# Ordering of GpSimd instructions against one another across the attention, layer-norm and expert phases by completion waits

A Trainium2 kernel in raw Bass, reviewed for correctness before it was run.

## The reference

~~~python
import numpy as np
import jax
import jax.numpy as jnp
def _softmax(x, axis=-1):
    return jax.nn.softmax(x, axis=axis)
def _gelu(x):
    return jax.nn.gelu(x, approximate=True)
def _silu(x):
    return jax.nn.silu(x)
def _sigmoid(x):
    return jax.nn.sigmoid(x)
def _layernorm(x, axis=-1, eps=1e-05):
    m = jnp.mean(x, axis=axis, keepdims=True)
    v = jnp.var(x, axis=axis, keepdims=True)
    return (x - m) / jnp.sqrt(v + eps)
def _scatter_add(tgt, idx, src, axis=0):
    return tgt.at[idx].add(src)
def _segment_sum(src, seg, n):
    return jax.ops.segment_sum(src, seg, n)
kernel_name = 'mk_seq_postln_d1_jaxref_r8_0a2040'
def setup_inputs(seed: int=0):
    np.random.seed(seed)
    _w = jnp.asarray
    def _L0_attn_setup():
        import jax, jax.numpy as jnp
        import numpy as np
        N_HEAD = 16
        PAGE_SIZE = 32
        ROPE_THETA = 10000.0
        def _rope_tables(T, D, dtype):
            inv = 1.0 / ROPE_THETA ** (np.arange(0, D, 2, dtype=np.float32) / D)
            ang = np.outer(np.arange(T, dtype=np.float32), inv)
            return (jnp.asarray(np.cos(ang), dtype), jnp.asarray(np.sin(ang), dtype))
        def _apply_rope(x, cos, sin):
            x1 = x[..., 0::2]
            x2 = x[..., 1::2]
            c = cos[None, :, None, :]
            s = sin[None, :, None, :]
            out = jnp.stack([x1 * c - x2 * s, x1 * s + x2 * c], axis=-1)
            return out.reshape(x.shape)
        key = jax.random.key(seed)
        ks = jax.random.split(key, 6)
        B, T, E = (2, 256, 128)
        L = E // 2
        sc = lambda fan: 1.0 / np.sqrt(fan)
        return {'x': jax.random.normal(ks[0], (B, T, E), jnp.float32), 'wq': jax.random.normal(ks[1], (E, E), jnp.float32) * sc(E), 'w_down': jax.random.normal(ks[2], (E, L), jnp.float32) * sc(E), 'wk_up': jax.random.normal(ks[3], (L, E), jnp.float32) * sc(L), 'wv_up': jax.random.normal(ks[4], (L, E), jnp.float32) * sc(L), 'wo': jax.random.normal(ks[5], (E, E), jnp.float32) * sc(E)}
    _L0_attn_in = _L0_attn_setup()
    def _L0_ffn_setup():
        import jax, jax.numpy as jnp
        import numpy as np
        D, H, O, E, TOPK = (128, 512, 128, 8, 2)
        B, S = (4, 128)
        key = jax.random.key(seed)
        ks = jax.random.split(key, 12)
        std = 0.02
        return {'hidden_states': jax.random.normal(ks[0], (B, S, D), dtype=jnp.float32), 'norm_weight': jnp.ones((D,), dtype=jnp.float32), 'router_w': jax.random.normal(ks[1], (E, D), dtype=jnp.float32) * std, 'sw1': jax.random.normal(ks[2], (D, H), dtype=jnp.float32) * (1.0 / np.sqrt(D)), 'sb1': jnp.zeros((H,), dtype=jnp.float32), 'sw2': jax.random.normal(ks[3], (H, O), dtype=jnp.float32) * (1.0 / np.sqrt(H)), 'sb2': jnp.zeros((O,), dtype=jnp.float32), 'ew1': jax.random.normal(ks[4], (E, D, H), dtype=jnp.float32) * (1.0 / np.sqrt(D)), 'eb1': jnp.zeros((E, H), dtype=jnp.float32), 'ew2': jax.random.normal(ks[5], (E, H, O), dtype=jnp.float32) * (1.0 / np.sqrt(H)), 'eb2': jnp.zeros((E, O), dtype=jnp.float32)}
    _L0_ffn_in = _L0_ffn_setup()
    _d = {'L0_attn_x': _L0_attn_in['x'], 'L0_attn_wq': _L0_attn_in['wq'], 'L0_attn_w_down': _L0_attn_in['w_down'], 'L0_attn_wk_up': _L0_attn_in['wk_up'], 'L0_attn_wv_up': _L0_attn_in['wv_up'], 'L0_attn_wo': _L0_attn_in['wo'], 'L0_ffn_norm_weight': _L0_ffn_in['norm_weight'], 'L0_ffn_router_w': _L0_ffn_in['router_w'], 'L0_ffn_sw1': _L0_ffn_in['sw1'], 'L0_ffn_sb1': _L0_ffn_in['sb1'], 'L0_ffn_sw2': _L0_ffn_in['sw2'], 'L0_ffn_sb2': _L0_ffn_in['sb2'], 'L0_ffn_ew1': _L0_ffn_in['ew1'], 'L0_ffn_eb1': _L0_ffn_in['eb1'], 'L0_ffn_ew2': _L0_ffn_in['ew2'], 'L0_ffn_eb2': _L0_ffn_in['eb2']}
    _x0 = _d['L0_attn_x']
    _d['L0_attn_x'] = jax.random.normal(jax.random.fold_in(jax.random.key(seed), 1), (8, 512, 128), dtype=_x0.dtype)
    del _x0
    return _d
def reference(L0_attn_x, L0_attn_wq, L0_attn_w_down, L0_attn_wk_up, L0_attn_wv_up, L0_attn_wo, L0_ffn_norm_weight, L0_ffn_router_w, L0_ffn_sw1, L0_ffn_sb1, L0_ffn_sw2, L0_ffn_sb2, L0_ffn_ew1, L0_ffn_eb1, L0_ffn_ew2, L0_ffn_eb2):
    def _L0_attn_ref(x, wq, w_down, wk_up, wv_up, wo):
        import jax, jax.numpy as jnp
        import numpy as np
        N_HEAD = 16
        PAGE_SIZE = 32
        ROPE_THETA = 10000.0
        def _rope_tables(T, D, dtype):
            inv = 1.0 / ROPE_THETA ** (np.arange(0, D, 2, dtype=np.float32) / D)
            ang = np.outer(np.arange(T, dtype=np.float32), inv)
            return (jnp.asarray(np.cos(ang), dtype), jnp.asarray(np.sin(ang), dtype))
        def _apply_rope(x, cos, sin):
            x1 = x[..., 0::2]
            x2 = x[..., 1::2]
            c = cos[None, :, None, :]
            s = sin[None, :, None, :]
            out = jnp.stack([x1 * c - x2 * s, x1 * s + x2 * c], axis=-1)
            return out.reshape(x.shape)
        B, T, E = x.shape
        H = N_HEAD
        D = E // H
        q = (x @ wq).reshape(B, T, H, D)
        lat = x @ w_down
        k = (lat @ wk_up).reshape(B, T, H, D)
        v = (lat @ wv_up).reshape(B, T, H, D)
        cos, sin = _rope_tables(T, D, x.dtype)
        q = _apply_rope(q, cos, sin)
        k = _apply_rope(k, cos, sin)
        scale = 1.0 / jnp.sqrt(jnp.asarray(D, x.dtype))
        scores = jnp.einsum('bqhd,bkhd->bhqk', q, k) * scale
        pages = jnp.arange(T) // PAGE_SIZE
        allowed = pages[None, :] <= pages[:, None]
        scores = jnp.where(allowed[None, None], scores, jnp.finfo(scores.dtype).min)
        attn = jax.nn.softmax(scores, axis=-1)
        out = jnp.einsum('bhqk,bkhd->bqhd', attn, v).reshape(B, T, E)
        return out @ wo
    def _L0_ffn_ref(hidden_states, norm_weight, router_w, sw1, sb1, sw2, sb2, ew1, eb1, ew2, eb2):
        import jax, jax.numpy as jnp
        import numpy as np
        D, H, O, E, TOPK = (128, 512, 128, 8, 2)
        B, S = (4, 128)
        b, s, d = hidden_states.shape
        var = jnp.mean(jnp.square(hidden_states), axis=-1, keepdims=True)
        normed = hidden_states * jax.lax.rsqrt(var + 1e-08) * norm_weight
        shared = jnp.maximum(normed @ sw1 + sb1, 0.0) @ sw2 + sb2
        flat = normed.reshape(-1, d)
        T = flat.shape[0]
        probs = jax.nn.sigmoid(flat @ router_w.T)
        scores, idx = jax.lax.top_k(probs, TOPK)
        w = scores / (jnp.sum(scores, axis=-1, keepdims=True) + 1e-06)
        comb = jnp.zeros((T, E), dtype=flat.dtype)
        comb = comb.at[jnp.arange(T)[:, None], idx].add(w)
        h = jnp.maximum(jnp.einsum('td,edh->teh', flat, ew1) + eb1[None, :, :], 0.0)
        eo = jnp.einsum('teh,eho->teo', h, ew2) + eb2[None, :, :]
        routed = jnp.einsum('teo,te->to', eo, comb)
        return shared + routed.reshape(b, s, -1)
    x = L0_attn_x
    x = _layernorm(x + _L0_attn_ref(x, L0_attn_wq, L0_attn_w_down, L0_attn_wk_up, L0_attn_wv_up, L0_attn_wo), axis=-1)
    x = _layernorm(x + _L0_ffn_ref(x, L0_ffn_norm_weight, L0_ffn_router_w, L0_ffn_sw1, L0_ffn_sb1, L0_ffn_sw2, L0_ffn_sb2, L0_ffn_ew1, L0_ffn_eb1, L0_ffn_ew2, L0_ffn_eb2), axis=-1)
    return x
_drawn_inputs = setup_inputs
def setup_inputs(seed=0):
    import zlib
    import numpy as np
    out = dict(_drawn_inputs(seed))
    spreads = {'L0_ffn_norm_weight': (1.0, 0.2),
     'L0_ffn_sb1': (0.0, 0.1),
     'L0_ffn_sb2': (0.0, 0.1),
     'L0_ffn_eb1': (0.0, 0.1),
     'L0_ffn_eb2': (0.0, 0.1)}
    factors = {}
    for name, (base, spread) in spreads.items():
        noise = np.random.default_rng([zlib.crc32(name.encode()), seed]).standard_normal(out[name].shape)
        drawn = base * np.exp(spread * noise) if base else spread * noise
        out[name] = jnp.asarray(drawn.astype(out[name].dtype))
    for name, factor in factors.items():
        out[name] = (out[name] * factor).astype(out[name].dtype)
    return out
~~~

## The kernel before

This version failed with a data race:

~~~text
RaceCondition: Serialization hazard (Pool instruction with Q7 core 0 writing SBUF partitions 64-79 then Pool instruction with Q7 core 4 writing SBUF partitions 64-79): the earlier instruction is Pool instruction #17 and engine Pool is only synchronized with Pool instructions through #15 when the current instruction issues; two Q7 cores both reading, or both writing, the same 16 SBUF partitions at the same time can corrupt data and hang the Pool engine (seen on trn2 hardware). Make the Pool engine wait for the earlier instruction's completion before it issues the current one.
Earlier instruction:
I-12576 :  PL Memset out=[dt.bfloat16@recycled_set+1581056:[[24576, 3], [1, 4096]]] mode=Const constant=16256  update:S[stack_ones2]++1
Current instruction:
I-12579 :  PL TensorTensor wait:S[spare_free0]>=6 out=[dt.float32@turned_set:[[512, 128], [1, 512]]] in=[dt.float32@turned_set:[[512, 128], [1, 512]], dt.float32@raw_set:[[512, 128], [1, 512]]] op=AluOpType.add  update:S[rope]++1
~~~

Parts that the change does not touch are left out, as marked.

~~~python
from contextlib import ExitStack
import numpy as np
import concourse.bass as bass
from concourse import mybir
F32 = mybir.dt.float32
BF16 = mybir.dt.bfloat16
F32R = mybir.dt.float32r
U32 = mybir.dt.uint32
ACT = mybir.ActivationFunctionType
ALU = mybir.AluOpType
AXIS_X = mybir.AxisListType.X
P = 128
N_HEAD = 16
PAGE = 32
ROPE_THETA = 10000.0
TOPK = 2
LN_EPS = 1e-5
RMS_EPS = 1e-8
TOPK_EPS = 1e-6
HALF = 64
PARTS = 3
TERMS = [(0, 0), (0, 1), (1, 0), (1, 1), (0, 2), (2, 0)]
MASK_BIG = -1.0e38
class Engine:
    def __init__(self, engine):
        self.engine, self.past = engine, {}
    def wait_ge(self, sem, value):
        if value > self.past.get(sem.name, 0):
            self.past[sem.name] = value
            self.engine.wait_ge(sem, value)
def due(starts, step, offset=0):
    return [b for b, first in starts.items() if first + offset == step]
def build(nc, x, wq, w_down, wk_up, wv_up, wo, norm_weight, router_w, sw1, sb1, sw2, sb2,
          ew1, eb1, ew2, eb2, rope_cos, rope_sin, rope_swap, mask_rows, ident_in,
          before_in, prior_in, region_in, thresholds_in, upto_in, tile_index_in, out):
    B, T, E = x.shape
    L = w_down.shape[1]
    D = E // N_HEAD
    NE, _, H = ew1.shape
    assert E == P and D == 8 and T == 512
    QT = T // P
    NT = B * QT
    HT = H // P
    NP = N_HEAD // 2
    GH = 4
    NG = N_HEAD // GH
    PPB = P // PAGE
    N_MASK = QT * (PPB - 1)
    ROW_TERM = PARTS
    ROW_MASK = ROW_TERM + D * len(TERMS)
    assert ROW_MASK + N_MASK <= HALF
    SCALE = 1.0 / float(np.sqrt(D))
    VW = 32
    SLOTS = 10
    LEAD = 6
    NSTACK = 3
    FT = 2 * P
    ROWS = NT * P + FT
    N_TILES = NT * P * TOPK // FT + NE - 1
    MAX_E_TILES = NT * P // FT
    NPROB = 12
    N_SHARED = NT // 2
    N_UNITS = N_TILES + N_SHARED
    NGATHER = 8
    GROUPS = B * NG
    STEPS = (GROUPS + LEAD + 1) * SLOTS
    FIRST = LEAD * SLOTS
    PER_B = NG * SLOTS
    PROJECT = {0: -40, 1: 0, 2: 24} | {b: FIRST + PER_B * (b - 3) for b in range(3, B)}
    MAXIMA = {b: PER_B * (b + 1) for b in range(B)}
    VALUES = {b: PER_B * (b + 1) + 10 for b in range(B)}
    LOADS = {0: -1, 1: 35} | {b: PER_B * b - 20 for b in range(2, B)}
    FINISH = {b: FIRST + PER_B * (b + 1) + 3 for b in range(B)}
    SPLIT = {f: STEPS + 3 * n for n, f in enumerate([*range(1, NE + 1), 0])}
    LAST = STEPS + 60
    P0, PS = 0, (6, 21)
    F0 = 2
    spare = {}
    for step in range(min(PROJECT.values()), LAST):
        if step == 0:
            spare["weights", 0] = len(spare)
        for b in due(MAXIMA, step, 3):
            spare["maxima", b] = len(spare)
        for b in due(VALUES, step):
            spare["values", b] = len(spare)
        for b in due(PROJECT, step, P0):
            spare["xT", b] = len(spare)
        for b in due(PROJECT, step, 3):
            spare["lat", b] = len(spare)
        for s in range(2):
            for b in due(PROJECT, step, PS[s]):
                spare["qk", b, s] = len(spare)
            for b in due(PROJECT, step, PS[s] + 3):
                spare["swap", b, s] = len(spare)
        for j in range(QT):
# ... lines 96 to 108 left out
    with ctx:
        def sb(name, shape, dt=F32, side="left"):
            return ctx.enter_context(nc.sbuf_tensor(name, shape, dt, side=side))
        def sem(name):
            return ctx.enter_context(nc.semaphore(name))
        psum = ctx.enter_context(nc.psum_tensor("psum", [P, 8, 512], F32))
        EXP_BANKS, MAX_BANKS, PV_BANK, MISC_BANKS = (0, 1), (3, 4, 2), 5, (6, 7)
# ... lines 116 to 140 left out
        W = H + HT * E
        Q_WORDS, K_WORDS = NP * T // 2, 2 * NP * T // 2
        S_WORDS = Q_WORDS + K_WORDS
        rec = ExitStack()
        recycled = rec.enter_context(nc.sbuf_tensor("recycled", [P, 2 * S_WORDS], F32, side="right"))
        w_sb = recycled[:, 0:(NE + 1) * W].rearrange("p (f w) -> p f w", w=W)
        FIRST_FFNS = S_WORDS // W
# ... lines 148 to 169 left out
        def asb(name, shape, dt=F32):
            return att.enter_context(nc.sbuf_tensor(name, shape, dt))
# ... lines 172 to 224 left out
        scr_qk = nc.dram_tensor("scr_qk", [B, 2, P, PARTS, T], BF16, kind="Internal").ap()
        xs_dram = nc.dram_tensor("xs_dram", [NE * ROWS + FT, E], F32, kind="Internal").ap()
        ys_dram = nc.dram_tensor("ys_dram", [N_TILES * FT, E], F32, kind="Internal").ap()
        scr_m = nc.dram_tensor("scr_m", [B, PARTS * N_HEAD, T], BF16, kind="Internal").ap()
# ... lines 229 to 233 left out
        s_clear = [sem(f"stack_clear{i}") for i in range(NSTACK)]
        s_ones = [sem(f"stack_ones{i}") for i in range(NSTACK)]
        s_mask = [sem(f"stack_mask{i}") for i in range(NSTACK)]
        s_setup, s_filled = sem("setup"), sem("filled")
        s_cos, s_rope, s_r1, s_mid, s_low = (sem(n) for n in ("cos", "rope", "rest1", "mid", "low"))
        s_high = sem("high")
        s_store = [sem(f"qk_store{s}") for s in range(2)]
# ... lines 241 to 246 left out
        s_pv, s_outT = sem("pv"), sem("outT")
        s_norm, s_added, s_mom, s_rms, s_ln, s_xn = (sem(n) for n in ("norm", "added", "mom", "rms", "ln", "xn"))
        s_xnlo, s_route, s_rows = sem("xn_lo"), sem("route"), sem("rows")
        s_scatter = [sem(f"scatter{i}") for i in range(2)]
        s_whi, s_wlo = sem("w_hi"), sem("w_lo")
# ... lines 252 to 256 left out
        s_hid, s_g, s_ghi = sem("hid"), sem("g"), sem("g_hi")
        s_glo_r, s_glo_s = sem("g_lo_routed"), sem("g_lo_shared")
        s_o, s_yT, s_yturn, s_y = sem("o"), sem("yT"), sem("y_turned"), sem("y")
        s_gather = [sem(f"gather{i}") for i in range(NGATHER)]
        s_comb, s_frstd, s_final, s_out = sem("combined"), sem("f_rstd"), sem("final"), sem("out")
        pe, act, dve, pool, sp = (Engine(e) for e in (nc.tensor, nc.scalar, nc.vector, nc.gpsimd, nc.sync))
        N_CONST = 16 * 7
        N_MASKS = 4
        PLAN_STEPS = 20
        def spare_bank(key):
            return psum[:, MISC_BANKS[spare[key] % 2], :]
        def full(key):
            return s_full[spare[key] % 2], spare[key] // 2 + 1
        def freed(key):
            return s_free[spare[key] % 2], spare[key] // 2 + 1
        def bank_before(key):
            return s_free[spare[key] % 2], spare[key] // 2
        def load_of(b):
            return 16 * 26 * (b // NSTACK + 1)
        PV_AT = {0: 0, 1: 1, 3: 2, 2: 3}
        def probs_at(G, s):
            return (G * SLOTS + s) % NPROB
        def pv_of_slot(G, s):
            return 4 * G + 1 + (0 if s < GH else 2 if s < 2 * GH else 3)
        def exp_plan(g, s):
            if s < GH:
                return [(g * GH + s, 0, 0)]
            if s < 2 * GH:
                return [(g * GH + s - GH, 1, 0), (g * GH + s - GH, 3, 3 * P)]
            return [(g * GH + 2 * (s - 2 * GH) + i, 2, 2 * P * i) for i in range(2)]
        def max_plan(g, s):
            if s < GH:
                return [(g * GH + s, 3, 0)]
            if s < 2 * GH:
                return [(g * GH + s - GH, 2, 0), (g * GH + s - GH, 0, 3 * P)]
            return [(g * GH + 2 * (s - 2 * GH) + i, 1, 2 * P * i) for i in range(2)]
        def scores_at(step):
            M, s = divmod(step, SLOTS)
            return M - LEAD, M, s
        rows_of = lambda dram, first: dram[bass.ds(first, FT), :].rearrange("(j p) e -> p j e", p=P)
        def after_attention(engine):
            engine.wait_ge(*full(("rank", B - 1)))
            engine.wait_ge(*freed(("router", B - 1)))
            engine.wait_ge(s_rows, B)
            engine.wait_ge(s_xnlo, B)
            engine.wait_ge(s_outT, GROUPS)
        def after_split(engine):
# ... lines 304 to 306 left out
        def sync_program():
# ... lines 308 to 318 left out
            def load_stacks(b):
# ... lines 320 to 322 left out
                sp.wait_ge(s_mask[i], 16 * N_MASKS)
                sp.wait_ge(s_ones[i], 2)
                sp.wait_ge(s_zeros, 1)
                for s in range(2):
# ... lines 327 to 362 left out
            for b in range(2, B):
                load_x(b)
            for step in range(PROJECT[0], LAST):
                if step == 0:
                    place_masks(1)
# ... lines 368 to 378 left out
                for s in range(2):
                    for b in due(PROJECT, step, PS[s] + 13):
                        sp.wait_ge(s_low, 2 * b + s + 1)
                        dma(scr_qk[b, s], parts[:, :, :]).then_inc(s_store[s], 16)
                for b in due(LOADS, step):
# ... lines 384 to 392 left out
            for e_ in range(NE):
                first = nc.sync.value_load(region_end[0:1, e_:e_ + 1], min_val=0, max_val=NE * ROWS - FT)
                dma(rows_of(xs_dram, first), zeros[:, :, :]).then_inc(s_pad, 16)
            after_attention(sp)
            def fetch(u):
# ... lines 398 to 419 left out
        def tensor_program():
# ... lines 421 to 447 left out
            def pv(G, kt):
                b, g = divmod(G, NG)
                pe.wait_ge(s_exp, G * SLOTS + {0: GH, 1: 2 * GH, 3: 2 * GH, 2: SLOTS}[kt])
                if kt == 0:
                    pe.wait_ge(s_setup, 1)
                    pe.wait_ge(s_outT, G)
                    pe.wait_ge(*freed(("values", b)))
                at = {0: (0, 0), 1: (GH, 0), 3: (GH, 3 * P)}
                for i in range(GH):
# ... lines 457 to 462 left out
                ins.then_inc(s_pv, 1)
            for step in range(PROJECT[0], LAST):
                X, M, s = scores_at(step)
                if 0 <= X < GROUPS:
# ... lines 467 to 493 left out
                for b in due(VALUES, step):
                    bank = spare_bank(("values", b))
                    pe.wait_ge(*bank_before(("values", b)))
                    pe.wait_ge(*freed(("lat", b)))
                    for j in range(QT):
                        ins = mm(bank[:, j * P:(j + 1) * P], latT[b % NSTACK][:, j * P:(j + 1) * P],
                                 wv_sb[:, :], start=True, stop=True)
                    ins.then_inc(full(("values", b))[0], 1)
                for b in due(PROJECT, step, P0):
                    bank = spare_bank(("xT", b))
                    pe.wait_ge(*bank_before(("xT", b)))
# ... lines 505 to 508 left out
                    ins.then_inc(full(("xT", b))[0], 1)
                for b in due(PROJECT, step, 3):
                    pe.wait_ge(*bank_before(("lat", b)))
                    pe.wait_ge(*freed(("xT", b)))
                    mm(spare_bank(("lat", b))[0:L, :], wdown_sb[:, :], xT[:, :], start=True, stop=True
                       ).then_inc(full(("lat", b))[0], 1)
                for s_ in range(2):
                    for b in due(PROJECT, step, PS[s_]):
                        key = ("qk", b, s_)
                        pe.wait_ge(*bank_before(key))
                        w, src = ((wq_sb[:, :], xT[:, :]), (wk_sb[:, :], latT[b % NSTACK][:, :]))[s_]
                        pe.wait_ge(*freed(("lat", b)))
                        mm(spare_bank(key), w, src, start=True, stop=True).then_inc(full(key)[0], 1)
                    for b in due(PROJECT, step, PS[s_] + 3):
                        key = ("swap", b, s_)
                        pe.wait_ge(*bank_before(key))
# ... lines 525 to 609 left out
            def project_out(u):
                bank = psum[:, 6 + u % 2, :]
                w = w2_cur[u % 2] if u < N_TILES else w_split[:, 0, 1, :, :]
                if u < N_TILES:
                    pe.wait_ge(s_w2, u + 1)
                    pe.wait_ge(s_glo_r, u + 1)
                else:
                    pe.wait_ge(s_glo_s, u - N_TILES + 1)
# ... lines 618 to 634 left out
        def scalar_program():
            activate = nc.scalar.activation
            for step in range(PROJECT[0], LAST):
# ... lines 638 to 647 left out
                if s == 3 and 1 <= X <= GROUPS:
                    G = X - 1
# ... lines 650 to 660 left out
                for b in due(VALUES, step, 1):
                    act.wait_ge(*full(("values", b)))
                    act.wait_ge(s_setup, 1)
                    act.wait_ge(s_pv, 4 * NG * (b - 1))
                    activate(v_aug[b % 2][:, :, :, 0:D],
                             spare_bank(("values", b)).rearrange("p (q h d) -> p q h d", q=QT, d=D), ACT.Copy
                             ).then_inc(freed(("values", b))[0], 1)
                for b in due(PROJECT, step, P0 + 1):
                    act.wait_ge(*full(("xT", b)))
                    if b >= 1:
                        act.wait_ge(*full(("qk", b - 1, 0)))
                    activate(xT[:, :], spare_bank(("xT", b)), ACT.Copy).then_inc(freed(("xT", b))[0], 1)
                for b in due(PROJECT, step, 4):
                    act.wait_ge(*full(("lat", b)))
                    if b >= NSTACK:
                        act.wait_ge(*full(("values", b - NSTACK)))
                    activate(latT[b % NSTACK][:, :], spare_bank(("lat", b))[0:L, :], ACT.Copy
                             ).then_inc(freed(("lat", b))[0], 1)
                for s_ in range(2):
                    for b in due(PROJECT, step, PS[s_] + 1):
                        act.wait_ge(*full(("qk", b, s_)))
                        act.wait_ge(s_low, 2 * b + s_)
                        activate(raw[:, :], spare_bank(("qk", b, s_)), ACT.Copy,
                                 scale=SCALE if s_ == 0 else 1.0).then_inc(freed(("qk", b, s_))[0], 1)
                    for b in due(PROJECT, step, PS[s_] + 8):
                        act.wait_ge(s_rope, 2 * b + s_ + 1)
                        if s_ == 1:
# ... lines 688 to 696 left out
                for b in due(FINISH, step, 28):
                    act.wait_ge(*full(("xnT", b)))
                    act.wait_ge(s_xnlo, b)
                    activate(xnT[:, :], spare_bank(("xnT", b)), ACT.Copy)
                    activate(xnT_hi[:, b * QT:(b + 1) * QT, :].rearrange("p q t -> p (q t)"),
# ... lines 702 to 707 left out
                for f in due(SPLIT, step):
                    act.wait_ge(s_weights, 16 * 2 * (NE + 1))
                    act.wait_ge(s_pv, 4 * GROUPS)
                    act.wait_ge(s_mneg, 4 * B)
                    act.wait_ge(s_low, 2 * B)
                    for s_ in range(2):
                        act.wait_ge(s_store[s_], 16 * B)
# ... lines 715 to 720 left out
            for i in range(-1, N_UNITS + 7):
# ... lines 722 to 726 left out
                if 0 <= i < N_UNITS:
# ... lines 728 to 730 left out
                    for t4 in range(HT):
# ... lines 732 to 735 left out
                        if 2 <= u < N_TILES + 2:
                            act.wait_ge(s_glo_r, u - 1)
                        elif u >= 2:
                            act.wait_ge(s_glo_s, u - N_TILES - 1)
# ... lines 740 to 750 left out
        def vector_program():
# ... lines 752 to 754 left out
            def ones_rows(i):
                dve.wait_ge(s_clear[i], 1)
                for hp in range(2):
                    v.memset(k_stack[i][HALF * hp:HALF * hp + PARTS, hp, :, :], 1.0).then_inc(s_ones[i], 1)
            open_stack(0)
            dve.wait_ge(s_maskin, 16)
            v.tensor_copy(mask_bf[:, :, :], mask_f32[:, :, :]).then_inc(s_mask_bf, 1)
            ones_rows(0)
            v.memset(zeros[:, :, :], 0.0).then_inc(s_zeros, 1)
            for step in range(PROJECT[0], LAST):
                if step == 0:
                    open_stack(1)
# ... lines 767 to 812 left out
                for s_ in range(2):
                    for b in due(PROJECT, step, PS[s_] + 4):
                        dve.wait_ge(*full(("swap", b, s_)))
                        dve.wait_ge(s_low, 2 * b + s_)
                        v.tensor_tensor(turned[:, :], spare_bank(("swap", b, s_)), sin_sb[:, :], ALU.mult
                                        ).then_inc(freed(("swap", b, s_))[0], 1)
                    for b in due(PROJECT, step, PS[s_] + 12):
                        dve.wait_ge(s_r1, 2 * b + s_ + 1)
                        v.tensor_copy(parts[:, 1, :], raw[:, :]).then_inc(s_mid, 1)
                for j in range(QT):
# ... lines 823 to 849 left out
                for k in range(2):
                    for b in due(FINISH, step, 22 + k):
                        dve.wait_ge(s_rms, 6 * b + 6)
                        for j in (2 * k, 2 * k + 1):
                            v.tensor_scalar(x_tok[:, b * QT + j, :], x_tok[:, b * QT + j, :], moments[:, j, 0:1],
# ... lines 855 to 938 left out
                for f in due(SPLIT, step, 1):
                    raw_w = w_sb[:, f, :].rearrange("p (w h) -> p w h", w=2)
                    dve.wait_ge(s_whi, list(SPLIT).index(f) + 1)
                    v.tensor_tensor(w_split[:, f, :, 1, :], raw_w, w_split[:, f, :, 0, :].bitcast(F32),
                                    ALU.subtract).then_inc(s_wlo, 1)
            dve.wait_ge(s_xnlo, B)
            dve.wait_ge(s_outT, GROUPS)
            dve.wait_ge(*freed(("rank", B - 1)))
# ... lines 947 to 956 left out
            dve.wait_ge(s_plan, 4)
            v.tensor_reduce(cum[:, :], cum_all[:, :, :], AXIS_X, ALU.add).then_inc(s_plan, 1)
            per_tile = lambda a: a[:, :].unsqueeze(1).broadcast_to([P, N_TILES, NE])
            dve.wait_ge(s_plan, 5)
            v.tensor_tensor(passed[:, :, :], tile_index[:, :, :], per_tile(cum), ALU.is_ge).then_inc(s_plan, 1)
            dve.wait_ge(s_plan, 6)
            v.tensor_tensor(passed_n[:, :, :], passed[:, :, :], per_tile(n_tiles), ALU.mult).then_inc(s_plan, 1)
            dve.wait_ge(s_plan, 7)
            v.tensor_reduce(t_before[:, :], passed_n[:, :, :], AXIS_X, ALU.add).then_inc(s_plan, 1)
            v.tensor_reduce(t_expert[:, :], passed[:, :, :], AXIS_X, ALU.add).then_inc(s_plan, 1)
            dve.wait_ge(s_plan, 9)
            v.tensor_tensor(t_before[:, :], tile_index[:, :, 0], t_before[:, :], ALU.subtract).then_inc(s_plan, 1)
            v.tensor_scalar(t_row[:, :], t_expert[:, :], float(ROWS), None, ALU.mult).then_inc(s_plan, 1)
            dve.wait_ge(s_plan, 11)
            v.scalar_tensor_tensor(out=t_row[:, :], in0=t_before[:, :], scalar=float(FT), in1=t_row[:, :],
                                   op0=ALU.mult, op1=ALU.add).then_inc(s_plan, 1)
            v.tensor_scalar(table[:, 0, :], t_expert[:, :], float(NE - 1), None, ALU.min).then_inc(s_plan, 1)
            dve.wait_ge(s_plan, 12)
            v.tensor_scalar(table[:, 1, :], t_row[:, :], float(NE * ROWS), None, ALU.min).then_inc(s_table, 1)
            v.tensor_tensor(delta[:, :], cum[:, :], n_tiles[:, :], ALU.subtract).then_inc(s_plan, 1)
            dve.wait_ge(s_plan, 14)
            v.scalar_tensor_tensor(out=delta[:, :], in0=delta[:, :], scalar=float(FT), in1=region[:, :],
                                   op0=ALU.mult, op1=ALU.subtract).then_inc(s_plan, 1)
            dve.wait_ge(s_plan, 15)
            v.tensor_copy(step_[:, :], delta[:, :]).then_inc(s_plan, 1)
            dve.wait_ge(s_plan, 16)
            v.tensor_tensor(step_[:, 1:], delta[:, 1:], delta[:, 0:NE - 1], ALU.subtract).then_inc(s_plan, 1)
            rows_x = row_of[:, :, :].rearrange("p k t -> p (k t)")
            each = lambda a: a[:, :].unsqueeze(1).broadcast_to([P, TOPK * NT, NE])
            dve.wait_ge(s_plan, 17)
            dve.wait_ge(s_rows, B)
            v.tensor_tensor(inside, rows_x.unsqueeze(2).broadcast_to([P, TOPK * NT, NE]), each(region),
                            ALU.is_ge).then_inc(s_plan, 1)
            dve.wait_ge(s_plan, 18)
            v.tensor_tensor(inside, inside, each(step_), ALU.mult).then_inc(s_plan, 1)
            dve.wait_ge(s_plan, 19)
            v.tensor_reduce(shift[:, :], inside, AXIS_X, ALU.add).then_inc(s_plan, 1)
            dve.wait_ge(s_plan, 20)
            v.tensor_tensor(row_y[:, :, :].rearrange("p k t -> p (k t)"), rows_x, shift[:, :], ALU.add
                            ).then_inc(s_rowy, 1)
            dve.wait_ge(s_table, 1)
            dve.wait_ge(s_wlo, NE + 1)
            expert = {}
            def combine(m):
                for i in (2 * m, 2 * m + 1):
                    at = 9 * m + 4 * (i % 2)
                    dve.wait_ge(s_gather[i % NGATHER], 32 * (i // NGATHER + 1))
                    dve.wait_ge(s_y, N_TILES + m + 1)
                    for k in range(TOPK):
                        if k:
                            dve.wait_ge(s_comb, at + 1)
                        v.scalar_tensor_tensor(out=x_tok[:, i, :], in0=gathered[i % NGATHER][:, k, :],
                                               scalar=share[:, k, i:i + 1], in1=x_tok[:, i, :],
                                               op0=ALU.mult, op1=ALU.add).then_inc(s_comb, 1)
                    dve.wait_ge(s_comb, at + 2)
                    v.bn_stats(f_stats[:, i % 2, :], x_tok[:, i, :]).then_inc(s_comb, 1)
                    dve.wait_ge(s_comb, at + 3)
                    v.bn_aggr(f_moments[m % 4][:, i % 2, :], f_stats[:, i % 2, :]).then_inc(s_comb, 1)
                dve.wait_ge(s_comb, 9 * m + 8)
                v.tensor_scalar(f_rstd[m // 2 % 2][:, m % 2 * 2:m % 2 * 2 + 2], f_moments[m % 4][:, :, 1],
                                LN_EPS, None, ALU.add).then_inc(s_comb, 1)
            for i in range(-1, N_UNITS + 7):
                if 0 <= i + 1 < N_TILES:
                    u = i + 1
                    expert[u] = v.value_load(table[0:1, 0, u:u + 1], min_val=0, max_val=NE - 1)
                    dve.wait_ge(s_hid, 2 * (u - 1))
                    v.tensor_copy(w1_cur[u % 2][:, :, :],
                                  w_split[:, bass.ds(expert[u] + 1, 1), 0, :, :].squeeze(1)).then_inc(s_w1, 1)
                if 0 <= i - 1 < N_UNITS:
                    u = i - 1
                    dve.wait_ge(s_g, 2 * u + 2)
                    dve.wait_ge(s_o, u - 1)
                    v.tensor_copy(g_hi[u % 2][:, :, :], g_f[u % 2][:, :, :]).then_inc(s_ghi, 1)
                    if u >= N_TILES:
                        dve.wait_ge(s_ghi, u + 1)
                        v.tensor_tensor(g_lo[u % 2][:, :, :], g_f[u % 2][:, :, :],
                                        g_hi[u % 2][:, :, :].bitcast(F32), ALU.subtract).then_inc(s_glo_s, 1)
                if 0 <= i + 1 < N_TILES:
                    u = i + 1
                    dve.wait_ge(s_xhi, u + 1)
                    dve.wait_ge(s_hid, 2 * (u - 1))
                    v.tensor_tensor(x_lo[u % 2][:, :], psum[:, u % 2, 0:FT], x_hi[u % 2][:, :].bitcast(F32),
                                    ALU.subtract).then_inc(s_xlo, 1)
                if 0 <= i - 3 < N_UNITS:
                    u = i - 3
                    y = psum[:, 6 + u % 2, FT:2 * FT].rearrange("p (j e) -> p j e", j=2)
                    dve.wait_ge(s_yturn, u + 1)
                    if u < N_TILES:
                        dve.wait_ge(s_ys[u % 3], 16 * (u // 3))
                        v.tensor_copy(y_out[u % 3][:, :, :], y).then_inc(s_y, 1)
                    else:
                        pair = slice(2 * (u - N_TILES), 2 * (u - N_TILES) + 2)
                        v.tensor_tensor(x_tok[:, pair, :], y, x_tok[:, pair, :], ALU.add).then_inc(s_y, 1)
                if 0 <= i - 1 < N_TILES:
                    u = i - 1
                    dve.wait_ge(s_o, u - 1)
                    v.tensor_copy(w2_cur[u % 2][:, :, :],
                                  w_split[:, bass.ds(expert[u] + 1, 1), 1, :, :].squeeze(1)).then_inc(s_w2, 1)
                if 0 <= i - 4 - N_TILES < N_SHARED:
                    combine(i - 4 - N_TILES)
                if 0 <= i - 6 - N_TILES < N_SHARED:
                    m = i - 6 - N_TILES
                    dve.wait_ge(s_frstd, m // 2 + 1)
                    for t in (2 * m, 2 * m + 1):
                        at = 2 * (m % 2) + t % 2
                        ins = v.tensor_scalar(x_tok[:, t, :], x_tok[:, t, :], f_moments[m % 4][:, t % 2, 0:1],
                                              f_rstd[m // 2 % 2][:, at:at + 1], ALU.subtract, ALU.mult)
                    ins.then_inc(s_final, 1)
        def gpsimd_program():
            g = nc.gpsimd
            for step in range(PROJECT[0], LAST):
                if step == SLOTS:
                    g.memset(stack_mem[2].bitcast(U32), 0).then_inc(s_clear[2], 1)
                    pool.wait_ge(s_clear[2], 1)
                    for hp in range(2):
                        g.memset(k_stack[2][HALF * hp:HALF * hp + PARTS, hp, :, :], 1.0).then_inc(s_ones[2], 1)
                for s_ in range(2):
                    for b in due(PROJECT, step, PS[s_] + 3):
                        pool.wait_ge(s_low, 2 * b + s_)
                        pool.wait_ge(*full(("swap", b, s_)))
                        g.tensor_tensor(raw[:, :], raw[:, :], cos_sb[:, :], ALU.mult).then_inc(s_cos, 1)
                    for b in due(PROJECT, step, PS[s_] + 5):
                        pool.wait_ge(s_cos, 2 * b + s_ + 1)
                        pool.wait_ge(*freed(("swap", b, s_)))
                        g.tensor_tensor(turned[:, :], turned[:, :], raw[:, :], ALU.add).then_inc(s_rope, 1)
                    for b in due(PROJECT, step, PS[s_] + 9):
                        pool.wait_ge(s_rope, 2 * b + s_ + 1)
                        pool.wait_ge(s_high, 2 * b + s_ + 1)
                        g.tensor_tensor(raw[:, :], turned[:, :], parts[:, 0, :], ALU.subtract).then_inc(s_r1, 1)
                    for b in due(PROJECT, step, PS[s_] + 13):
                        pool.wait_ge(s_r1, 2 * b + s_ + 1)
                        pool.wait_ge(s_mid, 2 * b + s_ + 1)
                        g.tensor_tensor(parts[:, 2, :], raw[:, :], parts[:, 1, :], ALU.subtract).then_inc(s_low, 1)
                for b in due(FINISH, step, 16):
                    var = moments[:, :, 1]
                    pool.wait_ge(s_half, 1)
                    pool.wait_ge(s_mom, 2 * QT * (b + 1))
                    g.tensor_scalar(rstd[:, :], var, LN_EPS, None, ALU.add).then_inc(s_rms, 1)
                    pool.wait_ge(s_rms, 6 * b + 1)
                    g.tensor_tensor(rstd[:, :], rstd[:, :], minus_half[:, :], ALU.pow).then_inc(s_rms, 1)
                    pool.wait_ge(s_rms, 6 * b + 2)
                    g.tensor_tensor(rms[:, :], rstd[:, :], rstd[:, :], ALU.mult).then_inc(s_rms, 1)
                    pool.wait_ge(s_rms, 6 * b + 3)
                    g.tensor_tensor(rms[:, :], rms[:, :], var, ALU.mult).then_inc(s_rms, 1)
                    pool.wait_ge(s_rms, 6 * b + 4)
                    g.tensor_scalar(rms[:, :], rms[:, :], RMS_EPS, None, ALU.add).then_inc(s_rms, 1)
                    pool.wait_ge(s_rms, 6 * b + 5)
                    g.tensor_tensor(rms[:, :], rms[:, :], minus_half[:, :], ALU.pow).then_inc(s_rms, 1)
                for b in due(FINISH, step, 30):
                    flat = lambda a: a[:, b * QT:(b + 1) * QT, :].rearrange("p q t -> p (q t)")
                    pool.wait_ge(*freed(("xnT", b)))
                    g.tensor_tensor(flat(xnT_lo), xnT[:, :], flat(xnT_hi).bitcast(F32), ALU.subtract
                                    ).then_inc(s_xnlo, 1)
                for n in range(TOPK * QT):
                    for b in due(FINISH, step, 42 + 2 * n):
                        j, k = divmod(n, TOPK)
                        pool.wait_ge(s_rows, b + 1)
                        g.indirect_dma_start(
                            xs_dram, bass.IndirectOffsetOnAxis(row_of[:, k, b * QT + j:b * QT + j + 1], 0),
                            xn[b % 2][:, j, :], None).then_inc(s_scatter[b % 2], 16)
            pool.wait_ge(s_wlo, NE + 1)
            def gather(i):
                for k in range(TOPK):
                    g.indirect_dma_start(gathered[i % NGATHER][:, k, :], None, ys_dram,
                                         bass.IndirectOffsetOnAxis(row_y[:, k, i:i + 1], 0)
                                         ).then_inc(s_gather[i % NGATHER], 16)
            for i in range(-1, N_UNITS + 7):
                if 0 <= i - 1 < N_TILES:
                    u = i - 1
                    pool.wait_ge(s_ghi, u + 1)
                    pool.wait_ge(s_o, u - 1)
                    g.tensor_tensor(g_lo[u % 2][:, :, :], g_f[u % 2][:, :, :], g_hi[u % 2][:, :, :].bitcast(F32),
                                    ALU.subtract).then_inc(s_glo_r, 1)
                if i - 3 == N_TILES - 1:
                    pool.wait_ge(s_rowy, 1)
                    for r in range(3):
                        pool.wait_ge(s_ys[r], 16 * len(range(r, N_TILES, 3)))
                    for n in range(NGATHER):
                        gather(n)
                if 0 <= i - 4 - N_TILES < N_SHARED:
                    m = i - 4 - N_TILES
                    for t in (2 * m, 2 * m + 1):
                        if t + NGATHER < NT:
                            pool.wait_ge(s_comb, 9 * m + 4 * (t % 2) + 2)
                            gather(t + NGATHER)
                    if m % 2:
                        pool.wait_ge(s_comb, 9 * m + 9)
                        both = f_rstd[m // 2 % 2]
                        g.tensor_tensor(both[:, :], both[:, :], minus_half[:, 0:4], ALU.pow).then_inc(s_frstd, 1)
        sync_program()
        tensor_program()
        scalar_program()
        vector_program()
        gpsimd_program()
_INS = ["L0_attn_x", "L0_attn_wq", "L0_attn_w_down", "L0_attn_wk_up", "L0_attn_wv_up", "L0_attn_wo",
        "L0_ffn_norm_weight", "L0_ffn_router_w", "L0_ffn_sw1", "L0_ffn_sb1", "L0_ffn_sw2", "L0_ffn_sb2",
        "L0_ffn_ew1", "L0_ffn_eb1", "L0_ffn_ew2", "L0_ffn_eb2"]
def shape_constants(T, E, n_expert, n_token):
    D = E // N_HEAD
    inv = 1.0 / ROPE_THETA ** (np.arange(0, D, 2, dtype=np.float32) / D)
    ang = np.outer(np.arange(T, dtype=np.float32), inv)
    cos, sin = np.cos(ang).astype(np.float32), np.sin(ang).astype(np.float32)
    pair = (np.arange(E) % D) // 2
    sign = np.where(np.arange(E) % 2 == 0, -1.0, 1.0).astype(np.float32)
    rope_cos = np.ascontiguousarray(cos[:, pair].T)
    rope_sin = np.ascontiguousarray((sin[:, pair] * sign).T)
    swap = np.zeros((E, E), np.float32)
    swap[np.arange(E) ^ 1, np.arange(E)] = 1.0
    t = np.arange(T)
    mask_q, mask_k = [], []
    for tile in range(T // P):
        for page in range(1, P // PAGE):
            start = tile * P
            mask_q.append(np.where((t >= start) & (t < start + page * PAGE), MASK_BIG, 0.0))
            mask_k.append(((t >= start + page * PAGE) & (t < start + (page + 1) * PAGE)) * 1.0)
    mask = np.stack([np.stack(mask_q), np.stack(mask_k)]).astype(np.float32)
    e = np.arange(n_expert)
    n_rows = n_token + 2 * P
    wide = lambda a: np.ascontiguousarray(np.broadcast_to(a.astype(np.float32), (P,) + a.shape))
    prior = np.triu(np.ones((P, P), np.float32), 1)
    n_tiles = n_token * TOPK // (2 * P) + n_expert - 1
    thresholds = np.broadcast_to(2 * P * np.arange(n_token // (2 * P)), (n_expert, n_token // (2 * P)))
    tile_index = np.broadcast_to(np.arange(n_tiles)[:, None], (n_tiles, n_expert))
    return [rope_cos, rope_sin, swap, mask, np.eye(P, dtype=np.float32), wide(e[None, :] < e[:, None]),
            prior, wide(e * n_rows), wide(thresholds), wide(e[None, :] <= e[:, None]), wide(tile_index)]
def kernel(**inputs):
    import numpy as _np
    import concourse.bacc as _bacc
    from concourse import mybir as _mybir
    from concourse.bass_utils import run_bass_kernel_spmd as _run
    nc = _bacc.Bacc("TRN2", target_bir_lowering=False, num_devices=1)
    arrays, args = {}, []
    def give(name, a):
        a = _np.ascontiguousarray(a)
        arrays[name] = a
        args.append(nc.dram_tensor(name, a.shape, _mybir.dt.from_np(a.dtype), kind="ExternalInput").ap())
    for name in _INS:
        give(f"in_{name}", inputs[name])
    B, T, E = inputs["L0_attn_x"].shape
    for i, a in enumerate(shape_constants(T, E, inputs["L0_ffn_ew1"].shape[0], B * T)):
        give(f"const_{i}", a)
    args.append(nc.dram_tensor("out", (B, T, E), F32, kind="ExternalOutput").ap())
    build(nc, *args)
    r = _run(nc, [arrays], core_ids=[0])
    return r.results[0]["out"]
~~~

## The change

The change makes the Pool engine wait for its own earlier instructions, so that two Q7 cores are never working on the same 16 partitions at once. The clear of the third attention stack and its ones rows are fenced on both sides with `s_cos`, `s_clear[2]` and `s_ones[2]`. Two helpers, `finish_done` and `project_done`, compute from the step schedule how many layer-norm and rope instructions have already been issued, and wait for those counts wherever the two chains interleave. The expert phase gains the same chaining through `s_xnlo`, `s_glo_r` and `s_frstd`.

~~~diff
--- before.py
+++ after.py
@@ -1063,16 +1063,27 @@
                                               f_rstd[m // 2 % 2][:, at:at + 1], ALU.subtract, ALU.mult)
                     ins.then_inc(s_final, 1)
         def gpsimd_program():
             g = nc.gpsimd
+            def begun(starts, step, offset):
+                return sum(first + offset < step for first in starts.values())
+            def finish_done(step):
+                pool.wait_ge(s_rms, 6 * begun(FINISH, step, 16))
+                pool.wait_ge(s_xnlo, begun(FINISH, step, 30))
+            def project_done(step):
+                pool.wait_ge(s_r1, sum(begun(PROJECT, step, PS[s_] + 9) for s_ in range(2)))
+                pool.wait_ge(s_low, sum(begun(PROJECT, step + 1, PS[s_] + 13) for s_ in range(2)))
             for step in range(PROJECT[0], LAST):
                 if step == SLOTS:
+                    pool.wait_ge(s_cos, 3)
                     g.memset(stack_mem[2].bitcast(U32), 0).then_inc(s_clear[2], 1)
                     pool.wait_ge(s_clear[2], 1)
                     for hp in range(2):
                         g.memset(k_stack[2][HALF * hp:HALF * hp + PARTS, hp, :, :], 1.0).then_inc(s_ones[2], 1)
+                    pool.wait_ge(s_ones[2], 2)
                 for s_ in range(2):
                     for b in due(PROJECT, step, PS[s_] + 3):
+                        finish_done(step)
                         pool.wait_ge(s_low, 2 * b + s_)
                         pool.wait_ge(*full(("swap", b, s_)))
                         g.tensor_tensor(raw[:, :], raw[:, :], cos_sb[:, :], ALU.mult).then_inc(s_cos, 1)
                     for b in due(PROJECT, step, PS[s_] + 5):
@@ -1083,13 +1094,16 @@
                         pool.wait_ge(s_rope, 2 * b + s_ + 1)
                         pool.wait_ge(s_high, 2 * b + s_ + 1)
                         g.tensor_tensor(raw[:, :], turned[:, :], parts[:, 0, :], ALU.subtract).then_inc(s_r1, 1)
                     for b in due(PROJECT, step, PS[s_] + 13):
+                        finish_done(step)
                         pool.wait_ge(s_r1, 2 * b + s_ + 1)
                         pool.wait_ge(s_mid, 2 * b + s_ + 1)
                         g.tensor_tensor(parts[:, 2, :], raw[:, :], parts[:, 1, :], ALU.subtract).then_inc(s_low, 1)
                 for b in due(FINISH, step, 16):
                     var = moments[:, :, 1]
+                    project_done(step)
+                    finish_done(step)
                     pool.wait_ge(s_half, 1)
                     pool.wait_ge(s_mom, 2 * QT * (b + 1))
                     g.tensor_scalar(rstd[:, :], var, LN_EPS, None, ALU.add).then_inc(s_rms, 1)
                     pool.wait_ge(s_rms, 6 * b + 1)
@@ -1104,8 +1118,10 @@
                     g.tensor_tensor(rms[:, :], rms[:, :], minus_half[:, :], ALU.pow).then_inc(s_rms, 1)
                 for b in due(FINISH, step, 30):
                     flat = lambda a: a[:, b * QT:(b + 1) * QT, :].rearrange("p q t -> p (q t)")
                     pool.wait_ge(*freed(("xnT", b)))
+                    project_done(step)
+                    finish_done(step)
                     g.tensor_tensor(flat(xnT_lo), xnT[:, :], flat(xnT_hi).bitcast(F32), ALU.subtract
                                     ).then_inc(s_xnlo, 1)
                 for n in range(TOPK * QT):
                     for b in due(FINISH, step, 42 + 2 * n):
@@ -1114,8 +1130,9 @@
                         g.indirect_dma_start(
                             xs_dram, bass.IndirectOffsetOnAxis(row_of[:, k, b * QT + j:b * QT + j + 1], 0),
                             xn[b % 2][:, j, :], None).then_inc(s_scatter[b % 2], 16)
             pool.wait_ge(s_wlo, NE + 1)
+            pool.wait_ge(s_xnlo, B)
             def gather(i):
                 for k in range(TOPK):
                     g.indirect_dma_start(gathered[i % NGATHER][:, k, :], None, ys_dram,
                                          bass.IndirectOffsetOnAxis(row_y[:, k, i:i + 1], 0)
@@ -1124,8 +1141,9 @@
                 if 0 <= i - 1 < N_TILES:
                     u = i - 1
                     pool.wait_ge(s_ghi, u + 1)
                     pool.wait_ge(s_o, u - 1)
+                    pool.wait_ge(s_glo_r, u)
                     g.tensor_tensor(g_lo[u % 2][:, :, :], g_f[u % 2][:, :, :], g_hi[u % 2][:, :, :].bitcast(F32),
                                     ALU.subtract).then_inc(s_glo_r, 1)
                 if i - 3 == N_TILES - 1:
                     pool.wait_ge(s_rowy, 1)
@@ -1140,8 +1158,10 @@
                             pool.wait_ge(s_comb, 9 * m + 4 * (t % 2) + 2)
                             gather(t + NGATHER)
                     if m % 2:
                         pool.wait_ge(s_comb, 9 * m + 9)
+                        pool.wait_ge(s_glo_r, N_TILES)
+                        pool.wait_ge(s_frstd, m // 2)
                         both = f_rstd[m // 2 % 2]
                         g.tensor_tensor(both[:, :], both[:, :], minus_half[:, 0:4], ALU.pow).then_inc(s_frstd, 1)
         sync_program()
         tensor_program()
~~~

## The check

The check is the build for the chip, then a run in the instruction-level simulator with its race detector on. The run must end, and the outputs must be finite and agree with the reference within bounds. The ways it can end:

A. it passes
B. a data race: two accesses to the same memory (SBUF, PSUM or DRAM) that nothing orders, a PSUM bank conflict among them
C. a semaphore race: a wait that different increments can meet, or an increment or clear that is not ordered with a wait and can change what the wait sees
D. deadlock or hang: instructions wait on each other for ever, whether the build finds the cycle, the simulator stops, or the run times out
E. NaN or inf turns up in an output or on the way
F. wrong values: finite, but they differ from the reference by more than the check allows
G. a read of memory that was never written or still holds another tile's data, or an access out of bounds
H. the build refuses the kernel: no space, an operand or instruction that the hardware rules do not allow, or a check of the builder such as low-precision accumulation
I. the chip stops the program with an error

## The review, before the run

**The reported pair.** The ones memset with `hp = 1` starts at partition 64 and has three rows, so Q7 core 0 writes partitions 64-79. The next rope add covers 128 partitions, and there core 4 writes 64-79. `pool.wait_ge(s_ones[2], 2)` now stands between them. Pool raises that semaphore once per `hp`, so the count is exactly 2.
- In front, the 128-partition clear is still separated by `pool.wait_ge(s_clear[2], 1)`.
- The `hp = 0` memset uses core 0 on partitions 0-15, its usual place.
- Every other Pool compute instruction visible starts at partition 0 with all rows, so core k stays on its own 16 partitions.

**`s_cos >= 3` at step 10.** The multiplies are issued at -40+9 = -31, -40+24 = -16 and 0+9 = 9. Three precede step 10 and the fourth comes at 24, so the wait can be met. The multiply at step 9 needs PE's swap for b=1, which does not use stack 2. No cycle arises. The later rope wait for 3 is dropped by `Engine.past`, which is sound because the engine has already waited.

**Counts in the helpers.** A self-wait hangs only if it asks for more than has been issued.
- FINISH is 103+40b. The `rms` chain runs at 119+40b with six increments, and `xnlo` runs at 133+40b with one.
- `begun` compares strictly, so `finish_done` counts only earlier steps. In the PROJECT blocks this is right, because FINISH blocks come later in the same trip.
- For b>=3, PROJECT is 60+40(b-3), so `low` for s=0 falls at 79, 119, 159 and onwards. It shares steps such as 119 with the `rms` chain. `project_done` uses `step + 1` for `s_low`, and the `low` block comes earlier in the loop body, so that increment is already issued.
- For b>=3, `r1` falls at residues 35 and 10 modulo 40, against 39 and 13 for the FINISH blocks, so the strict count misses nothing there.
- Zero counts emit no wait.

**Tail.** `s_xnlo` reaches 8 at step 413, below LAST = 450. `s_glo_r >= u` asks for the u earlier subtractions. N_TILES = 32+7 = 39, all issued by i=39, before the first `pow` at i=44. `s_frstd >= m // 2` gives 0, 1, 2 and so on, each one behind its own increment.

**Semaphore ownership.** In the code shown, `s_cos`, `s_r1`, `s_low`, `s_rms`, `s_xnlo`, `s_glo_r` and `s_frstd` are raised only by Pool, in order. No other engine's increment can meet these waits early.

**Buffers.**
- `raw`: ACT refills it after `s_low`, and Pool overwrites it after `full(swap)` and later after `s_rope`.
- `turned`: DVE writes it after `s_low`, and Pool adds after `freed(swap)`.
- `parts`: guarded through `s_high`, `s_mid` and `s_low`.
- `gathered`: refilled after `s_comb` reaches `9*m + 4*(t%2) + 2`, when both weighted adds are done. Nine increments per m match 4+4+1.
- `f_rstd`: two buffers, and the DVE final read precedes reuse, with DVE's own `s_comb` waits between them.

No operand, layout or arithmetic changes, so numerics and build legality stay as they were.

**Least trust: the indirect DMAs.** The Trainium skill (GPSIMD Engine Reference) says a pair of Q7 cores generates these descriptors. The scatters read `row_of` on 128 partitions, and they mix with rope instructions. For b=0, scatters issue at 145 and 147, then the multiply at 149. No new wait orders that multiply behind the scatter, and the final `pow` likewise follows fresh gathers. If the detector charged index reads to cores 0 and 1, this would be reported. The message shown concerns engine instructions and their access patterns, and nothing shown models descriptor generation that way.

A second doubt is that the earlier run stopped near step 11. Later phases, partly left out here, are not vouched for by that run. The change only adds order, so it cannot create a race there.

Chances: A 0.65, B 0.19, C 0.03, D 0.03, E 0.01, F 0.05, G 0.02, H 0.01, I 0.01.

Forecast: A.

## The result

The version deadlocked.

~~~text
DeadlockException: Deadlock detected!
simulate(): machine quiescent with 36 timeline(s) still parked — deadlock:
  core 0 I-12597: parked on SemWait { wait: SyncWait { sync_type: semaphore, id: 135, ant_name: Some("low"), wait_mode: sem_ge_imm, wait_value: Some(4), wait_reg: None }, receive_overhead_ns: 8 }
  core 0 I-133: parked on SemWait { wait: SyncWait { sync_type: semaphore, id: 135, ant_name: Some("low"), wait_mode: sem_ge_imm, wait_value: Some(4), wait_reg: None }, receive_overhead_ns: 0 }
  core 0 I-1379: parked on DeviceAcquire { device: Engine { engine: PE, component: WAIT_STAGE }, role: OTHER, parts: DeviceParts { mask: 65535, mode: 0 } }
  core 0 I-1379: parked on SemWait { wait: SyncWait { sync_type: semaphore, id: 103, ant_name: Some("spare_free1"), wait_mode: sem_ge_imm, wait_value: Some(8), wait_reg: None }, receive_overhead_ns: 29 }
  core 0 I-1381: parked on DeviceAcquire { device: Engine { engine: PE, component: WAIT_STAGE }, role: OTHER, parts: DeviceParts { mask: 65535, mode: 0 } }
  core 0 I-1382: parked on DeviceAcquire { device: Engine { engine: PE, component: WAIT_STAGE }, role: OTHER, parts: DeviceParts { mask: 65535, mode: 0 } }
  core 0 I-1384: parked on DeviceAcquire { device: Engine { engine: PE, component: WAIT_STAGE }, role: OTHER, parts: DeviceParts { mask: 65535, mode: 0 } }
  core 0 I-1385: parked on DeviceAcquire { device: Engine { engine: PE, component: WAIT_STAGE }, role: OTHER, parts: DeviceParts { mask: 65535, mode: 0 } }
  core 0 I-1387: parked on DeviceAcquire { device: Engine { engine: PE, component: WAIT_STAGE }, role: OTHER, parts: DeviceParts { mask: 65535, mode: 0 } }
  core 0 I-1388: parked on DeviceAcquire { device: Engine { engine: PE, component: WAIT_STAGE }, role: OTHER, parts: DeviceParts { mask: 65535, mode: 0 } }
  core 0 I-1390: parked on DeviceAcquire { device: Engine { engine: PE, component: WAIT_STAGE }, role: OTHER, parts: DeviceParts { mask: 65535, mode: 0 } }
  core 0 I-6023: parked on SemWait { wait: SyncWait { sync_type: semaphore, id: 135, ant_name: Some("low"), w
~~~

## The repair

A later version passed the same check. Against the failing version:

~~~diff
--- before.py
+++ after.py
@@ -60,19 +60,19 @@
     MAX_E_TILES = NT * P // FT
     NPROB = 12
     N_SHARED = NT // 2
     N_UNITS = N_TILES + N_SHARED
     NGATHER = 8
     GROUPS = B * NG
     STEPS = (GROUPS + LEAD + 1) * SLOTS
     FIRST = LEAD * SLOTS
     PER_B = NG * SLOTS
-    PROJECT = {0: -40, 1: 0, 2: 24} | {b: FIRST + PER_B * (b - 3) for b in range(3, B)}
+    PROJECT = {0: -40, 1: 0, 2: 26} | {b: FIRST + PER_B * (b - 3) for b in range(3, B)}
     MAXIMA = {b: PER_B * (b + 1) for b in range(B)}
     VALUES = {b: PER_B * (b + 1) + 10 for b in range(B)}
     LOADS = {0: -1, 1: 35} | {b: PER_B * b - 20 for b in range(2, B)}
     FINISH = {b: FIRST + PER_B * (b + 1) + 3 for b in range(B)}
     SPLIT = {f: STEPS + 3 * n for n, f in enumerate([*range(1, NE + 1), 0])}
     LAST = STEPS + 60
     P0, PS = 0, (6, 21)
     F0 = 2
     spare = {}
~~~

## Why

**The fault is a wait of Pool on an increment that stands later in Pool's own stream.** Before each rope multiply Pool executes `pool.wait_ge(s_low, 2 * b + s_)`. In the code shown `s_low` is raised only by Pool, in the `PS[s_] + 13` block. The schedule table decides which of the two comes first.

With `PS = (6, 21)`, a batch with start S has these Pool steps:
- The multiply for `s_ = 0` is at S + 6 + 3 = S + 9.
- The `s_low` increment for `s_ = 1` is at S + 21 + 13 = S + 34.

The failing table has `PROJECT = {0: -40, 1: 0, 2: 24}`. The `s_low` increments for batches 0 and 1 therefore fall at steps -21, -6, 19 and 34. The batch 2 multiply for `s_ = 0` falls at step 24 + 9 = 33 and asks for `2 * 2 + 0` = 4.

In Pool's code order the wait for 4 is in trip 33 and the fourth increment is in trip 34. When Pool reaches trip 33 the semaphore holds 3. Pool stops there and never issues the subtraction that would make it 4. This agrees with the message, where two timelines are parked on `low` with value 4 and a third on `low` with its value cut off.

Other engines queue up behind it. At step 24 + 7 = 31 ACT waits for 4 before refilling `raw`. At step 34 SP waits for 4 before storing batch 1, and DVE has a wait for 4, behind its wait on `full(("swap", b, s_))`, before writing `turned`. In the code shown none of these stands in its own engine's stream before what the fourth increment needs: DVE's `s_mid` for batch 1 is at step 33 and Pool's `s_r1` at step 30. The PE line on `spare_free1` fits a bank not freed behind this stop, though its key cannot be counted because part of the bank table is left out.

**The change did not create this.** The wait and the table are the same in the version before. That version was stopped by the race at the rope add carrying `s_rope`, which is step 11 for batch 1, before trip 33 was reached. None of the added waits can be the one reported:
- At step 33 `finish_done` counts zero, since the first FINISH block is at step 119, and emits nothing.
- `project_done` is first called at step 119, where it asks for `low` 9.

**The repair** is the one number `2: 24` changed to `2: 26`. The batch 2 multiply moves to step 35, one trip after the fourth increment at 34. A value of 25 would not do (not run). The multiply would then share trip 34, and the `for s_ in range(2)` loop runs the `s_ = 0` multiply before the `s_ = 1` increment. Two batches need a gap of at least 26.

The other gaps satisfy this: 40 from batch 0 to 1, 34 from batch 2 to 3 after the repair, and 40 from there on. This is a cure, since the order in the stream now matches the wait. `spare` is computed from the same table, so bank numbering follows. No other line in the repair changes.

The evidence does not settle which engine each printed instruction number belongs to. `I-12597` lies close to the Pool numbers of the earlier message, which fits Pool.

## On a chip

Yes: Pool's sequencer would wait for a count that only its own later instruction can raise, so the kernel would hang and the execute would time out. This rests on the code's program order and on the Trainium skill (Debugging Trainium Hangs), which names unsatisfiable semaphore waits as a cause of kernel hangs; no run on a chip is shown.

## The review in hindsight

The forecast was A, with 0.03 on D. The review stated the right rule, "A self-wait hangs only if it asks for more than has been issued", but applied it only to the added waits. The old self-wait `pool.wait_ge(s_low, 2 * b + s_)`, printed in the diff right under `finish_done(step)`, was not counted.

For the multiplies it listed -31, -16 and 9 and added "the fourth comes at 24". It worked out `low` only "For b>=3", where the spacing is a regular 40. Batch 2 has the irregular start 24. One more line, with the multiply at 33 needing `low` 4 and the fourth `low` at 34, would have shown the hang.

It also noted that the earlier run stopped near step 11 and that later phases were not vouched for. From this it concluded only that added order "cannot create a race there". That left aside a hang already present in the older code, which the earlier stop had kept out of sight.

## What to carry to other kernels

When the previous version failed early, everything after that point is unproven, including waits that the change does not touch. For each wait of an engine on a semaphore that only this engine raises, find the trip of the wait and the trip of the increment and check that the increment comes first, down to the order of blocks within one trip. Do this for the irregular entries of a schedule table first: here a gap of 24 failed and 26 passed, while the regular spacing was 40.
